# A change to a kernel

A Trainium2 kernel in Tile for eight cores. Each change is traced through the code before it is run; then its result is given, and at the end why.

## The reference

~~~python
import numpy as np
import jax
import jax.numpy as jnp
def _softmax(x, axis=-1):
    return jax.nn.softmax(x, axis=axis)
def _gelu(x):
    return jax.nn.gelu(x, approximate=True)
def _silu(x):
    return jax.nn.silu(x)
def _sigmoid(x):
    return jax.nn.sigmoid(x)
def _layernorm(x, axis=-1, eps=1e-5):
    m = jnp.mean(x, axis=axis, keepdims=True)
    v = jnp.var(x, axis=axis, keepdims=True)
    return (x - m) / jnp.sqrt(v + eps)
def _scatter_add(tgt, idx, src, axis=0):
    return tgt.at[idx].add(src)
def _segment_sum(src, seg, n):
    return jax.ops.segment_sum(src, seg, n)
kernel_name = 'mk_conv_seq_d2_conv_nchw256_57440d'
def setup_float32(seed: int = 0):
    np.random.seed(seed)
    _w = jnp.asarray
    def _rec_inputs():
        import jax
        import jax.numpy as jnp
        _gk = jax.random.key(0)
        x = -0.0002928 + 1 * jax.random.normal(jax.random.fold_in(_gk, 1), (4, 256, 64, 64), jnp.float32)
        return x
    x = _rec_inputs()
    def _L0_conv_setup():
        import jax, jax.numpy as jnp
        import numpy as np
        B, C, W, H = (4, 256, 64, 64)
        D = C // 8
        key = jax.random.key(0)
        k1, k2, k3, k4, k5 = jax.random.split(key, 5)
        return {'x': jax.random.normal(k1, (B, C, W, H), dtype=jnp.float32), 'q_weight': jax.random.normal(k2, (D, C), dtype=jnp.float32) * 0.05, 'k_weight': jax.random.normal(k3, (D, C), dtype=jnp.float32) * 0.05, 'v_weight': jax.random.normal(k4, (C, C), dtype=jnp.float32) * 0.05, 'gamma': jax.random.normal(k5, (1,), dtype=jnp.float32)}
    _L0_conv_all = _L0_conv_setup()
    _L0_conv_in = {k: v for k, v in _L0_conv_all.items() if k in ('q_weight', 'k_weight', 'v_weight', 'gamma', )}
    del _L0_conv_all
    def _L1_conv_setup():
        import jax, jax.numpy as jnp
        import numpy as np
        key = jax.random.key(0)
        ks = jax.random.split(key, 6)
        B, C, W, H = (4, 256, 64, 64)
        Ci = C // 8
        s = 0.05
        return {'x': jax.random.normal(ks[0], (B, C, W, H), dtype=jnp.float32), 'wf': jax.random.normal(ks[1], (Ci, C), dtype=jnp.float32) * s, 'bf': jnp.zeros((Ci,), dtype=jnp.float32), 'wg': jax.random.normal(ks[2], (Ci, C), dtype=jnp.float32) * s, 'bg': jnp.zeros((Ci,), dtype=jnp.float32), 'wh': jax.random.normal(ks[3], (Ci, C), dtype=jnp.float32) * s, 'bh': jnp.zeros((Ci,), dtype=jnp.float32), 'wv': jax.random.normal(ks[4], (C, Ci), dtype=jnp.float32) * s, 'bv': jnp.zeros((C,), dtype=jnp.float32), 'gamma': jax.random.normal(ks[5], (1,), dtype=jnp.float32) * 0.1}
    _L1_conv_all = _L1_conv_setup()
    _L1_conv_in = {k: v for k, v in _L1_conv_all.items() if k in ('wf', 'bf', 'wg', 'bg', 'wh', 'bh', 'wv', 'bv', 'gamma', )}
    del _L1_conv_all
    return {
        "x": x,
        "L0_conv_q_weight": _L0_conv_in["q_weight"],
        "L0_conv_k_weight": _L0_conv_in["k_weight"],
        "L0_conv_v_weight": _L0_conv_in["v_weight"],
        "L0_conv_gamma": _L0_conv_in["gamma"],
        "L1_conv_wf": _L1_conv_in["wf"],
        "L1_conv_bf": _L1_conv_in["bf"],
        "L1_conv_wg": _L1_conv_in["wg"],
        "L1_conv_bg": _L1_conv_in["bg"],
        "L1_conv_wh": _L1_conv_in["wh"],
        "L1_conv_bh": _L1_conv_in["bh"],
        "L1_conv_wv": _L1_conv_in["wv"],
        "L1_conv_bv": _L1_conv_in["bv"],
        "L1_conv_gamma": _L1_conv_in["gamma"],
    }
def reference_float32(x, L0_conv_q_weight, L0_conv_k_weight, L0_conv_v_weight, L0_conv_gamma, L1_conv_wf, L1_conv_bf, L1_conv_wg, L1_conv_bg, L1_conv_wh, L1_conv_bh, L1_conv_wv, L1_conv_bv, L1_conv_gamma):
    import jax
    import jax.numpy as jnp
    def _L0_conv_ref(x, q_weight, k_weight, v_weight, gamma):
        import jax, jax.numpy as jnp
        import numpy as np
        B, C, W, H = (4, 256, 64, 64)
        D = C // 8
        b, c, w, h = x.shape
        n = w * h
        xf = x.reshape(b, c, n)
        q = jnp.einsum('dc,bcn->bdn', q_weight, xf)
        k = jnp.einsum('dc,bcn->bdn', k_weight, xf)
        v = jnp.einsum('oc,bcn->bon', v_weight, xf)
        energy = jnp.einsum('bdi,bdj->bij', q, k)
        attn = jax.nn.softmax(energy, axis=-1)
        out = jnp.einsum('bcj,bij->bci', v, attn)
        out = out.reshape(b, c, w, h)
        return gamma[0] * out + x
    def _L1_conv_ref(x, wf, bf, wg, bg, wh, bh, wv, bv, gamma):
        import jax, jax.numpy as jnp
        import numpy as np
        B, C, W, H = x.shape
        N = W * H
        xf = x.reshape(B, C, N)
        f = jnp.einsum('bcn,oc->bon', xf, wf) + bf[:, None]
        g = jnp.einsum('bcn,oc->bon', xf, wg) + bg[:, None]
        h = jnp.einsum('bcn,oc->bon', xf, wh) + bh[:, None]
        logits = jnp.einsum('bcq,bck->bqk', f, g)
        attn = jax.nn.softmax(logits, axis=-1)
        x0 = jnp.einsum('bck,bqk->bcq', h, attn)
        v = jnp.einsum('bcn,oc->bon', x0, wv) + bv[:, None]
        v = v.reshape(B, C, W, H)
        return v * gamma[0] + x
    def _gn(v, G=32, eps=1e-5):
        B_, C_, H_, W_ = v.shape
        g = v.reshape(B_, G, C_ // G, H_, W_)
        m = jnp.mean(g, axis=(2, 3, 4), keepdims=True)
        s = jnp.var(g, axis=(2, 3, 4), keepdims=True)
        return ((g - m) / jnp.sqrt(s + eps)).reshape(v.shape)
    def _ln_c(v, eps=1e-6):
        m = jnp.mean(v, axis=1, keepdims=True)
        s = jnp.var(v, axis=1, keepdims=True)
        return (v - m) / jnp.sqrt(s + eps)
    def _ln_t(v, eps=1e-5):
        m = jnp.mean(v, axis=-1, keepdims=True)
        s = jnp.var(v, axis=-1, keepdims=True)
        return (v - m) / jnp.sqrt(s + eps)
    def _to_tokens(v):
        B_, C_, H_, W_ = v.shape
        return v.reshape(B_, C_, H_ * W_).transpose(0, 2, 1)
    def _from_tokens(t, like):
        B_, C_, H_, W_ = like.shape
        return t.transpose(0, 2, 1).reshape(B_, C_, H_, W_)
    x = _L0_conv_ref(x, L0_conv_q_weight, L0_conv_k_weight, L0_conv_v_weight, L0_conv_gamma)
    x = _L1_conv_ref(x, L1_conv_wf, L1_conv_bf, L1_conv_wg, L1_conv_bg, L1_conv_wh, L1_conv_bh, L1_conv_wv, L1_conv_bv, L1_conv_gamma)
    return x
_drawn_inputs = setup_float32
def setup_float32(seed=0):
    import zlib
    import numpy as np
    out = dict(_drawn_inputs(seed))
    spreads = {'L1_conv_bf': (0.0, 0.8),
     'L1_conv_bg': (0.0, 0.8),
     'L1_conv_bh': (0.0, 0.8),
     'L1_conv_bv': (0.0, 0.8)}
    factors = {'L1_conv_wf': 6.906, 'L1_conv_wg': 6.792, 'L1_conv_wh': 6.804, 'L1_conv_wv': 6.628}
    for name, (base, spread) in spreads.items():
        noise = np.random.default_rng([zlib.crc32(name.encode()), seed]).standard_normal(out[name].shape)
        drawn = base * np.exp(spread * noise) if base else spread * noise
        out[name] = jnp.asarray(drawn.astype(out[name].dtype))
    for name, factor in factors.items():
        out[name] = (out[name] * factor).astype(out[name].dtype)
    return out
def setup_inputs():
    return {k: jnp.asarray(v).astype(jnp.bfloat16) for k, v in setup_float32(0).items()}
def reference(**inputs):
    out = reference_float32(**{k: v.astype(jnp.float32) for k, v in inputs.items()})
    return jax.tree.map(lambda v: v.astype(jnp.bfloat16), out)
~~~

## The kernel

This version passes the check below.

~~~python
import concourse.bass as bass
import concourse.tile as tile
from concourse import mybir
from concourse.masks import make_identity
from concourse.libnrt import (
    PhysicalAddress,
    get_dma_mask_from_physical,
    logical_to_physical_core_id,
)
F32 = mybir.dt.float32
BF16 = mybir.dt.bfloat16
F16 = mybir.dt.float16
AF = mybir.ActivationFunctionType
OP = mybir.AluOpType
AX = mybir.AxisListType
ET = mybir.EngineType
HALF = 2048
QC = 256
NCH = HALF // QC
MS = 4096.0
PIECE = 512
def input_shard_spec():
    return {"x": (("core_a", "core_b"), None, None, None)}
def kernel(tc, ins, outs):
    nc = tc.nc
    out = outs[0].rearrange("b (t p) h w -> p b t (h w)", p=128)
    x = ins["x"].rearrange("b (t p) h w -> p (b t) (h w)", p=128)
    import contextlib
    with contextlib.ExitStack() as es:
        const = es.enter_context(tc.sbuf_pool(name="const", bufs=1))
        work = es.enter_context(tc.sbuf_pool(name="work", bufs=2))
        ppool = es.enter_context(tc.sbuf_pool(name="pp", bufs=4))
        ps_s = es.enter_context(tc.psum_pool(name="ps_s", bufs=2))
        ps_b = es.enter_context(tc.psum_pool(name="ps_b", bufs=1))
        scratch = {"tags": [0, 1, 2, 3], "n": 0}
        def bank(shape, dt, name, tag=None):
            if tag is None:
                tag = scratch["tags"][scratch["n"] % len(scratch["tags"])]
                scratch["n"] += 1
            return ps_b.tile(shape, dt, name=name, tag=f"b{tag}")
        pid = nc.sync.partition_id()
        half = pid % 2
        identb = const.tile([128, 128], BF16, name="identb")
        identh = const.tile([128, 128], F16, name="identh")
        make_identity(nc, identb[:])
        make_identity(nc, identh[:])
        xsb = const.tile([128, 2, 2 * HALF], BF16, name="xsb")
        qk_nat = const.tile([64, 256], BF16, name="qk_nat")
        fgh_nat = const.tile([96, 256], BF16, name="fgh_nat")
        wv_nat = const.tile([128, 2, 256], BF16, name="wv_nat")
        wv1_nat = const.tile([128, 2, 32], BF16, name="wv1_nat")
        nc.scalar.dma_start(out=qk_nat[0:32], in_=ins["L0_conv_q_weight"][:, :])
        nc.scalar.dma_start(out=qk_nat[32:64], in_=ins["L0_conv_k_weight"][:, :])
        nc.scalar.dma_start(
            out=wv_nat[:],
            in_=ins["L0_conv_v_weight"][:, :].rearrange("(t p) c -> p t c", p=128),
        )
        for j in range(2):
            for h, off in ((0, half * HALF), (1, (1 - half) * HALF)):
                nc.sync.dma_start(
                    out=xsb[:, :, h * HALF + j * 1024 : h * HALF + (j + 1) * 1024],
                    in_=x[:, :, bass.ds(off + j * 1024, 1024)],
                )
        for i, w in enumerate(["wf", "wg", "wh"]):
            nc.sync.dma_start(
                out=fgh_nat[32 * i : 32 * i + 32], in_=ins["L1_conv_" + w][:, :]
            )
        nc.sync.dma_start(
            out=wv1_nat[:],
            in_=ins["L1_conv_wv"][:, :].rearrange("(t p) c -> p t c", p=128),
        )
        gam0 = const.tile([128, 1], BF16, name="gam0")
        gam1 = const.tile([128, 1], BF16, name="gam1")
        nc.sync.dma_start(
            out=gam0[:], in_=ins["L0_conv_gamma"][:].unsqueeze(0).to_broadcast([128, 1])
        )
        nc.sync.dma_start(
            out=gam1[:], in_=ins["L1_conv_gamma"][:].unsqueeze(0).to_broadcast([128, 1])
        )
        bcol = const.tile([128, 4], BF16, name="bcol")
        nc.gpsimd.memset(bcol[:], 0.0)
        nc.sync.dma_start(out=bcol[0:32, 0:1], in_=ins["L1_conv_bf"][:].unsqueeze(1))
        nc.sync.dma_start(out=bcol[64:96, 0:1], in_=ins["L1_conv_bf"][:].unsqueeze(1))
        nc.sync.dma_start(out=bcol[0:32, 1:2], in_=ins["L1_conv_bg"][:].unsqueeze(1))
        nc.sync.dma_start(out=bcol[0:32, 2:3], in_=ins["L1_conv_bh"][:].unsqueeze(1))
        bv_row = const.tile([1, 256], BF16, name="bv_row")
        nc.sync.dma_start(out=bv_row[:], in_=ins["L1_conv_bv"][:].unsqueeze(0))
        gam = const.tile([128, 2], F32, name="gam")
        bias = const.tile([128, 2], F32, name="bias")
        kbias = const.tile([128, 1], F32, name="kbias")
        nc.vector.memset(kbias[:], 0.0)
        nc.vector.memset(kbias[32:33, :], MS)
        nc.vector.memset(kbias[96:97, :], MS)
        bh = const.tile([32, 1], BF16, name="bh")
        def small_vectors():
            nc.vector.tensor_copy(gam[:, 0:1], gam0[:])
            nc.vector.tensor_copy(gam[:, 1:2], gam1[:])
            nc.vector.tensor_copy(bias[:], bcol[:, 0:2])
            nc.vector.memset(bias[32:33, 1:2], MS)
            nc.vector.tensor_copy(bh[:], bcol[0:32, 2:3])
        flag_i = const.tile([1, 1], mybir.dt.int32, name="flag_i")
        ident1 = const.tile([128, 128], F32, name="ident1")
        nc.gpsimd.tensor_copy(ident1[:], identb[:])
        ones = const.tile([128, 1], BF16, name="ones")
        nc.vector.memset(ones[:], 1.0)
        wq = const.tile([128, 2, 128], BF16, name="wq")
        wk = const.tile([128, 2, 192], BF16, name="wk")
        wf = const.tile([128, 2, 128], BF16, name="wf")
        wg = const.tile([128, 2, 128], BF16, name="wg")
        wh = const.tile([128, 2, 32], BF16, name="wh")
        wvT = const.tile([128, 2, 256], BF16, name="wvT")
        wv1 = const.tile([33, 256], F16, name="wv1")
        wv1b = const.tile([32, 256], BF16, name="wv1b")
        qa = const.tile([128, HALF], F16, name="qa")
        ka = const.tile([128, HALF], F16, name="ka")
        sq = const.tile([128, 2, HALF], BF16, name="sq")
        va = const.tile([128, 32, 258], F16, name="va")
        fa = const.tile([128, HALF], F16, name="fa")
        ga = const.tile([128, HALF], F16, name="ga")
        ha = const.tile([128, 32, 34], F16, name="ha")
        y16 = const.tile([128, 2, HALF], F16, name="y16")
        mxall = const.tile([128, 16, 8], F32, name="mxall")
        mx0 = const.tile([128, 16, 8], F32, name="mx0")
        mcol = [const.tile([128, 2, 128], F16, name=f"mcol{i}") for i in range(2)]
        gbuf = const.tile([128, 4, 8, 2, PIECE], BF16, name="gbuf")
        for t in (wq, wk, wf, wg):
            nc.vector.memset(t[:], 0.0)
        nc.gpsimd.memset(va[:, :, 256:257], 1.0)
        for t in mcol:
            nc.gpsimd.memset(t[:], 0.0)
        nc.gpsimd.memset(ga[64:128, :], 0.0)
        nc.gpsimd.memset(ga[96:97, :], MS)
        nc.gpsimd.memset(ha[:, :, 32:34], 1.0)
        def clamp_copy(eng, dst, src):
            eng(dst, src)
        def wt_qk():
            pt = bank([128, 2, 64], BF16, "pt")
            for c in range(2):
                nc.tensor.transpose(
                    pt[:, c, :], qk_nat[:, c * 128 : c * 128 + 128], identb[0:64, 0:64]
                )
            nc.vector.tensor_copy(wq[:, :, 0:32], pt[:, :, 0:32])
            nc.vector.tensor_copy(wq[:, :, 64:96], pt[:, :, 0:32])
            nc.vector.tensor_copy(wk[:, :, 64:96], pt[:, :, 32:64])
        def wt_v():
            pt = bank([128, 2, 256], BF16, "pt")
            for c in range(2):
                for o in range(2):
                    nc.tensor.transpose(
                        pt[:, c, o * 128 : o * 128 + 128],
                        wv_nat[:, o, c * 128 : c * 128 + 128],
                        identb[:],
                    )
            nc.scalar.copy(wvT[:], pt[:])
        def wt_l1():
            pt = bank([128, 2, 96], BF16, "pt")
            for c in range(2):
                nc.tensor.transpose(
                    pt[:, c, :], fgh_nat[:, c * 128 : c * 128 + 128], identb[0:96, 0:96]
                )
            nc.vector.tensor_copy(wf[:, :, 0:32], pt[:, :, 0:32])
            nc.vector.tensor_copy(wf[:, :, 64:96], pt[:, :, 0:32])
            nc.vector.tensor_copy(wg[:, :, 0:32], pt[:, :, 32:64])
            nc.vector.tensor_copy(wh[:], pt[:, :, 64:96])
            pt = bank([32, 256], BF16, "pt")
            for c in range(2):
                nc.tensor.transpose(pt[:, c * 128 : c * 128 + 128], wv1_nat[:, c, :], identb[:])
            nc.vector.tensor_copy(wv1[0:32, :], pt[:])
            nc.vector.tensor_copy(wv1b[:], pt[:])
            pb = bank([1, 256], F32, "pb")
            nc.tensor.matmul(pb[:], bh[:], wv1b[:], start=True, stop=True)
            nc.vector.tensor_tensor(wv1[32:33, :], pb[:], bv_row[:], OP.add)
        def proj_q(j):
            js = slice(j * 512, j * 512 + 512)
            pq = ps_s.tile([128, 512], F32, name="pq", tag="s")
            for c in range(2):
                nc.tensor.matmul(pq[:], wq[:, c, :], xsb[:, c, js], start=(c == 0), stop=(c == 1))
            nc.vector.tensor_copy(qa[:, js], pq[:])
            nc.vector.tensor_tensor(sq[:, 0, js], qa[:, js], qa[:, js], OP.mult)
        def proj_k(j):
            js = slice(j * 512, j * 512 + 512)
            pk = ps_s.tile([128, 512], F32, name="pk", tag="s")
            for h in range(2):
                for c in range(2):
                    nc.tensor.matmul(
                        pk[:],
                        wk[:, c, 64:192] if h == 0 else wk[:, c, 0:128],
                        xsb[:, c, h * HALF + j * 512 : h * HALF + j * 512 + 512],
                        start=(h == 0 and c == 0), stop=(h == 1 and c == 1),
                    )
            nc.scalar.activation(ka[:, js], pk[:], AF.Identity, bias=kbias[:])
            nc.vector.tensor_tensor(sq[:, 1, js], ka[:, js], ka[:, js], OP.mult)
        vorder = [t for j in range(16) for t in (j, 16 + j)]
        def proj_v(i):
            pv = bank([128, 2, 256], F32, "pv")
            t0, t1 = vorder[2 * i], vorder[2 * i + 1]
            for k, t in enumerate((t0, t1)):
                for c in range(2):
                    nc.tensor.matmul(
                        pv[:, k, :], xsb[:, c, t * 128 : t * 128 + 128], wvT[:, c, :],
                        start=(c == 0), stop=(c == 1),
                    )
            eng = nc.vector.tensor_copy if i in (5, 8, 10, 12, 14) else nc.scalar.copy
            eng(va[:, bass.ds(t0, 2, step=16), 0:256], pv[:])
        def norms1():
            pn = bank([128, 2, 16], F32, "pn")
            pn2 = bank([128, 16], F32, "pn2")
            for t in range(16):
                ts = slice(t * 128, t * 128 + 128)
                for dst, a, r in ((pn[:, 0], 0, 0), (pn[:, 1], 1, 0), (pn2[:], 1, 64)):
                    nc.tensor.matmul(
                        dst[:, t : t + 1], sq[r : r + 32, a, ts], ones[r : r + 32, :],
                        start=True, stop=True,
                    )
            nm = work.tile([128, 3], F32, name="nm")
            nc.vector.reduce_max(nm[:, 0:2], pn[:], axis=AX.X)
            nc.vector.reduce_max(nm[:, 2:3], pn2[:], axis=AX.X)
            nc.vector.tensor_tensor(nm[:, 1:2], nm[:, 1:2], nm[:, 2:3], OP.max)
            return nm
        def norms2(nm):
            pr = bank([1, 2, 128], F32, "prn")
            for k in range(2):
                nc.tensor.transpose(pr[:, k, :], nm[:, k : k + 1], ident1[:])
            n2 = work.tile([1, 2], F32, name="n2")
            nc.vector.reduce_max(n2[:], pr[:], axis=AX.X)
            fl = work.tile([1, 1], F32, name="fl")
            nc.vector.tensor_tensor(fl[:], n2[:, 0:1], n2[:, 1:2], OP.mult)
            nc.vector.tensor_scalar(flag_i[:], fl[:], 3600.0, None, OP.is_gt)
        def max_half(qt, kt, mx, t, jk, r):
            pm = bank([128, 512], F32, "pm")
            nc.tensor.matmul(
                pm[:],
                qt[64 * r : 64 * r + 64, t * 128 : t * 128 + 128],
                kt[64 * r : 64 * r + 64, jk * 512 : jk * 512 + 512],
                start=True, stop=True,
            )
            nc.vector.reduce_max(mx[:, t, 2 * jk + r : 2 * jk + r + 1], pm[:], axis=AX.X)
        def max_rows(qt, mx, c):
            mc = mcol[c % 2]
            mm = work.tile([128, 2], F32, name="mm", tag="mm", bufs=2)
            nc.vector.reduce_max(mm[:], mx[:, 2 * c : 2 * c + 2, :], axis=AX.X)
            nc.vector.tensor_scalar(
                mc[:, :, bass.ds(32, 2, step=64)],
                mm[:].unsqueeze(2).to_broadcast([128, 2, 2]),
                -1.0 / MS, None, OP.mult,
            )
        def max_rows2(qt, c, tag=None):
            mc = mcol[c % 2]
            pr = bank([128, 2, 128], F16, "pr", tag)
            for t in range(2):
                nc.tensor.transpose(pr[:, t, :], mc[:, t, :], identh[:])
            for r in (32, 96):
                nc.vector.tensor_copy(
                    qt[r : r + 1, c * QC : c * QC + QC],
                    pr[r : r + 1, :, :].rearrange("p a b -> p (a b)"),
                )
        stiles, ptiles, accs = {}, {}, {}
        def S(L, c, j):
            qt, kt = ((qa, ka), (fa, ga))[L]
            s = ps_s.tile([128, 2, 2, QC], F32, name="s", tag="s")
            for jj in range(2):
                for r in range(2):
                    k0 = (2 * j + jj) * 128
                    nc.tensor.matmul(
                        s[:, r, jj, :],
                        kt[64 * r : 64 * r + 64, k0 : k0 + 128],
                        qt[64 * r : 64 * r + 64, c * QC : c * QC + QC],
                        start=True, stop=True,
                    )
            p = ppool.tile([128, 2, 2, QC], BF16, name="p", tag="p")
            nc.scalar.activation(p[:], s[:], AF.Exp)
            ptiles[L, c, j] = p
        def PV(L, c, j):
            vt, nv = ((va, 257), (ha, 33))[L]
            if j == 0 and L == 0:
                accs[L, c] = [
                    bank([128, nv], F32, f"acc{t}", 2 * (c % 2) + t) for t in range(2)
                ]
            elif j == 0:
                both = bank([128, 2, 64], F32, "both", c % 2)
                accs[L, c] = [both[:, t, 0:nv] for t in range(2)]
            acc, p = accs[L, c], ptiles.pop((L, c, j))
            for t in range(2):
                for r in range(2):
                    for jj in range(2):
                        nc.tensor.matmul(
                            acc[t][:],
                            p[:, r, jj, t * 128 : t * 128 + 128],
                            vt[:, 16 * r + 2 * j + jj, 0:nv],
                            start=(j == 0 and r == 0 and jj == 0 and (L == 0 or t == 0)),
                            stop=(j == 7 and r == 1 and jj == 1),
                            **({} if L == 0 else dict(skip_group_check=True)),
                        )
        def norm_out(L, c):
            acc = accs.pop((L, c))
            nv = (256, 33)[L]
            os = []
            for t in range(2):
                rc = work.tile([128, 1], F32, name="rc", tag="rc", bufs=4)
                nc.vector.reciprocal(rc[:], acc[t][:, 256 - 224 * L : 257 - 224 * L])
                o = work.tile([128, nv], F16, name=f"o{L}", tag=f"o{L}", bufs=4)
                nc.vector.tensor_scalar(
                    o[:], acc[t][:, 0:nv], rc[:], gam[:, L : L + 1], OP.mult, OP.mult
                )
                os.append(o)
            return os
        def y_part(c, os):
            cs = slice(c * QC, c * QC + QC)
            pT = bank([128, 2, QC], F16, "pT")
            for t in range(2):
                for h in range(2):
                    nc.tensor.transpose(
                        pT[:, h, t * 128 : t * 128 + 128],
                        os[t][:, h * 128 : h * 128 + 128], identh[:],
                    )
            nc.vector.tensor_tensor(y16[:, :, cs], pT[:], xsb[:, :, cs], OP.add)
        def fgh_part(c):
            cs = slice(c * QC, c * QC + QC)
            pf = bank([128, 2, QC], F32, "pf")
            for w, k in ((wf, 0), (wg, 1)):
                for h in range(2):
                    nc.tensor.matmul(
                        pf[:, k, :], w[:, h, :], y16[:, h, cs], start=(h == 0), stop=(h == 1)
                    )
            ph = bank([128, 2, 32], F32, "ph")
            for t in range(2):
                for h in range(2):
                    q0 = c * QC + t * 128
                    nc.tensor.matmul(
                        ph[:, t, :], y16[:, h, q0 : q0 + 128], wh[:, h, :],
                        start=(h == 0), stop=(h == 1),
                    )
            nc.vector.tensor_scalar(ga[0:64, cs], pf[0:64, 1, :], bias[0:64, 1:2], None, OP.add)
            nc.vector.tensor_scalar(fa[:, cs], pf[:, 0, :], bias[:, 0:1], None, OP.add)
            nc.vector.tensor_copy(ha[:, 2 * c : 2 * c + 2, 0:32], ph[:])
        order = es.enter_context(
            tc.manual_schedule(engines={ET.PE, ET.Activation, ET.DVE})
        )
        wt_qk()
        wt_v()
        for j in (0, 1):
            proj_q(j)
        for j in (0, 1):
            proj_k(j)
        for j in (2, 3):
            proj_q(j)
        for i in range(4):
            proj_v(i)
        for j in (2, 3):
            proj_k(j)
        for i in range(4, 7):
            proj_v(i)
        nm = norms1()
        for i in range(7, 10):
            proj_v(i)
        norms2(nm)
        for i in range(10, 16):
            proj_v(i)
        small_vectors()
        wt_l1()
        unsafe = nc.values_load(flag_i[:])
        with tc.If(unsafe > 0):
            for c in range(NCH):
                for t in (2 * c, 2 * c + 1):
                    for jk in range(4):
                        for r in range(2):
                            max_half(qa, ka, mx0, t, jk, r)
                max_rows(qa, mx0, c)
                max_rows2(qa, c)
        with tc.collective(
            replica_groups=[list(range(8))], shared_outs=[ga[:], ha[:], gbuf[:]], sems=8
        ) as cc:
            xs, outsem = cc.sems[0:4], cc.sems[4:8]
            def exchange(i):
                gs = slice(i * 512, i * 512 + 512)
                for arm in tc.SwitchCoreId([ET.Pool], n=128):
                    me = arm.pa
                    to = PhysicalAddress.from_phys(me.phys ^ 1)
                    mask = get_dma_mask_from_physical(me.phys, me.phys ^ 1)
                    kw = dict(
                        remote_sem=xs[i], pid=to.pnc, routing_id=to.rid, dma_engine_mask=mask
                    )
                    cc.remote_dma(ga[64:96, gs], ga[0:32, gs], **kw)
                    cc.remote_dma(
                        ha[:, 16 + 4 * i : 20 + 4 * i, :].rearrange("p a b -> p (a b)"),
                        ha[:, 4 * i : 4 * i + 4, :].rearrange("p a b -> p (a b)"),
                        **kw,
                    )
                cc.wait_inc(xs[i], 32, acquire=[ga[64:96, gs], ha[:, 16 + 4 * i : 20 + 4 * i, :]])
            todo = []
            done = set()
            def more(step, tiles, groups):
                for t in tiles:
                    for g in groups:
                        todo.extend((step, t, g, r) for r in range(2))
            now = {"pe": 0.0, "dve": 0.0}
            def cost(pe, dve):
                now["pe"] += pe
                now["dve"] = max(now["dve"], now["pe"]) + dve if dve else now["dve"]
            def next_pair(step):
                if todo and todo[0][0] <= step and now["dve"] <= now["pe"]:
                    for _ in range(2):
                        u = todo.pop(0)[1:]
                        done.add(u)
                        max_half(fa, ga, mxall, *u)
                    cost(0.27, 1.2)
            S(0, 0, 0)
            S(0, 0, 1)
            pend = None
            for c in range(NCH):
                scratch["tags"] = [2 - 2 * (c % 2), 3 - 2 * (c % 2)]
                for j in range(8):
                    PV(0, c, j)
                    cost(1.06, 0)
                    if j + 2 < 8:
                        S(0, c, j + 2)
                    elif c + 1 < NCH:
                        S(0, c + 1, j - 6)
                    cost(0.27, 0)
                    k = 8 * c + j
                    if pend is not None and j == 1:
                        y_part(c - 1, pend)
                        cost(0.53, 0.35)
                    elif pend is not None and j == 2:
                        fgh_part(c - 1)
                        cost(0.6, 1.0)
                        pend = None
                        g = c // 2
                        if c % 2 == 0:
                            exchange(g - 1)
                            more(k + 1, range(2 * c - 2, 2 * c), range(g - 1))
                            more(k + 4, range(2 * c), [g - 1])
                        else:
                            more(k + 1, range(2 * c - 2, 2 * c), range(g))
                    elif j:
                        next_pair(k)
                cost(0, 1.2)
                pend = norm_out(0, c)
            y_part(NCH - 1, pend)
            fgh_part(NCH - 1)
            exchange(3)
            more(0, range(2 * NCH - 2, 2 * NCH), range(3))
            def left(c):
                return [
                    (t, k, r)
                    for k in range(4) for t in (2 * c, 2 * c + 1) for r in range(2)
                    if (t, k, r) not in done
                ]
            def x0_part(os, tag):
                px = bank([33, QC], F16, "px", tag)
                for t in range(2):
                    nc.tensor.transpose(px[:, t * 128 : t * 128 + 128], os[t][:], identh[:])
                x0 = work.tile([33, QC], F16, name="x0", tag="x0")
                nc.vector.tensor_copy(x0[:], px[:])
                return x0
            ots = {}
            def out_part(c, x0, tag):
                i = c // 2
                if c % 2 == 0:
                    ots[i] = work.tile([128, 2, PIECE], BF16, name="ot", tag="ot", bufs=2)
                ot = ots[i]
                po = bank([128, 2, QC], F32, "po", tag)
                for h in range(2):
                    nc.tensor.matmul(
                        po[:, h, :], wv1[:, h * 128 : h * 128 + 128], x0[:], start=True, stop=True
                    )
                o0 = (c % 2) * QC
                nc.vector.tensor_tensor(
                    ot[:, :, o0 : o0 + QC], po[:], y16[:, :, c * QC : c * QC + QC], OP.add
                )
                if c % 2 == 0:
                    return
                nc.sync.dma_start(out=out[:, 0, :, i * PIECE : i * PIECE + PIECE], in_=ot[:])
                for arm in tc.SwitchCoreId([ET.Pool, ET.SP], n=256):
                    lg, node = arm.logical, arm.node_id_4
                    root = logical_to_physical_core_id(lg - lg % 8, node)
                    if lg % 8 == 0:
                        inc = 0
                        for r in range(1, 8):
                            src = logical_to_physical_core_id(lg + r, node)
                            inc += get_dma_mask_from_physical(src, root).bit_count()
                        cc.wait_inc(outsem[i], inc, acquire=[gbuf[:, i]])
                        for r in range(1, 8):
                            n0 = (r % 2) * HALF + i * PIECE
                            nc.sync.dma_start(
                                out=out[:, r // 2, :, n0 : n0 + PIECE], in_=gbuf[:, i, r]
                            )
                    else:
                        to = PhysicalAddress.from_phys(root)
                        cc.remote_dma(
                            gbuf[:, i, lg % 8].rearrange("p a b -> p (a b)"),
                            ot[:].rearrange("p a b -> p (a b)"),
                            remote_sem=outsem[i],
                            pid=to.pnc, routing_id=to.rid,
                            dma_engine_mask=get_dma_mask_from_physical(arm.pa.phys, root),
                        )
            scratch["tags"] = [2, 3]
            fill, fill_due = [], {}
            small = [0]
            def pair(p):
                for u in p:
                    max_half(fa, ga, mxall, *u)
                cost(0.27, 1.2)
            def rows(c):
                max_rows(fa, mxall, c)
                cost(0, 0.35)
            def rows2(c):
                max_rows2(fa, c, small[0])
                cost(0.1, 0.6)
            for _ in range(3):
                if todo:
                    now["pe"] = now["dve"]
                    next_pair(0)
            for c in range(NCH):
                us = left(c)
                fill += [lambda p=us[i : i + 2]: pair(p) for i in range(0, len(us), 2)]
                fill += [lambda c=c: rows(c), lambda c=c: rows2(c)]
                if c == 0:
                    for f in fill:
                        f()
                    fill = []
                fill_due[c] = len(fill)
            S(1, 0, 0)
            S(1, 0, 1)
            pend = None
            x0 = None
            ndone = 0
            now = {"pe": 0.0, "dve": 0.0}
            for c in range(NCH):
                small[0] = (c + 1) % 2
                for j in range(8):
                    k = 8 * c + j
                    start = now["pe"]
                    if j == 6 and c + 1 < NCH:
                        while ndone < fill_due[c + 1]:
                            fill[ndone]()
                            ndone += 1
                    if j + 2 < 8:
                        S(1, c, j + 2)
                    elif c + 1 < NCH:
                        S(1, c + 1, j - 6)
                    PV(1, c, j)
                    cost(0.6, 0)
                    if pend is not None and j == 2:
                        x0 = x0_part(pend, (c + 1) % 2)
                        cost(0.15, 0.3)
                    elif pend is not None and j == 4:
                        out_part(c - 1, x0, (c + 1) % 2)
                        cost(0.3, 0.65)
                        pend = None
                    if ndone < len(fill) and now["dve"] <= now["pe"] + 0.1:
                        fill[ndone]()
                        ndone += 1
                    now["pe"] = max(now["pe"], start + 0.93)
                pend = norm_out(1, c)
                cost(0, 0.9)
            out_part(NCH - 1, x0_part(pend, 0), 0)
~~~

## The check

Each version is built for the chip and then run in the instruction-level simulator with its race detector on. The run must end, and the outputs must be finite and agree with the reference within bounds. A version can fail by a data race, a semaphore race, a deadlock, NaN or inf, wrong values, a read of memory that it has not written, or a refusal by the build. The simulator fills memory that was never written with NaN and refuses most reads of bytes that still belong to an earlier tile. Tile gives a tile its slot at its first write; tiles of one tag take their slots in the order in which the code first writes them, while other ready work may be reordered; a deadlock over slots is found when the kernel is built. The race detector takes semaphore waits and drains, with what follows from them, as order. Queue order serves between TensorE's matmuls and transposes, except in the row-tile case below; on another engine it does not order a compute instruction's write after an earlier compute instruction's read, whatever the distance. It also counts as data races, when nothing orders them, two engines on one PSUM bank and 32-partition quadrant, reads included; two matmuls from different row tiles of one tiling mode into one bank and quadrant; and two Pool instructions in which different Q7 cores both read or both write the same 16 partitions, the cores being counted from each operand's start partition. A wait on an engine's compute instruction covers its earlier compute instructions. Most reads of SBUF or PSUM bytes last written under another tensor's name are refused, padding included.

## Change 1, to the kernel above

~~~diff
--- before.py
+++ after.py
@@ -121,13 +121,11 @@
         y16 = const.tile([128, 2, HALF], F16, name="y16")
         mxall = const.tile([128, 16, 8], F32, name="mxall")
         mx0 = const.tile([128, 16, 8], F32, name="mx0")
-        mcol = [const.tile([128, 2, 128], F16, name=f"mcol{i}") for i in range(2)]
+        mcol = const.tile([128, NCH, 2, 2], F16, name="mcol")
         gbuf = const.tile([128, 4, 8, 2, PIECE], BF16, name="gbuf")
         for t in (wq, wk, wf, wg):
             nc.vector.memset(t[:], 0.0)
         nc.gpsimd.memset(va[:, :, 256:257], 1.0)
-        for t in mcol:
-            nc.gpsimd.memset(t[:], 0.0)
         nc.gpsimd.memset(ga[64:128, :], 0.0)
         nc.gpsimd.memset(ga[96:97, :], MS)
         nc.gpsimd.memset(ha[:, :, 32:34], 1.0)
@@ -235,25 +233,17 @@
                 start=True, stop=True,
             )
             nc.vector.reduce_max(mx[:, t, 2 * jk + r : 2 * jk + r + 1], pm[:], axis=AX.X)
-        def max_rows(qt, mx, c):
-            mc = mcol[c % 2]
+        def max_rows(qt, mx, c, lo, hi, mc):
             mm = work.tile([128, 2], F32, name="mm", tag="mm", bufs=2)
-            nc.vector.reduce_max(mm[:], mx[:, 2 * c : 2 * c + 2, :], axis=AX.X)
-            nc.vector.tensor_scalar(
-                mc[:, :, bass.ds(32, 2, step=64)],
-                mm[:].unsqueeze(2).to_broadcast([128, 2, 2]),
-                -1.0 / MS, None, OP.mult,
-            )
-        def max_rows2(qt, c, tag=None):
-            mc = mcol[c % 2]
-            pr = bank([128, 2, 128], F16, "pr", tag)
+            nc.vector.reduce_max(mm[:], mx[:, 2 * c : 2 * c + 2, lo:hi], axis=AX.X)
+            nc.vector.tensor_scalar(mc, mm[:], -1.0 / MS, None, OP.mult)
             for t in range(2):
-                nc.tensor.transpose(pr[:, t, :], mc[:, t, :], identh[:])
-            for r in (32, 96):
-                nc.vector.tensor_copy(
-                    qt[r : r + 1, c * QC : c * QC + QC],
-                    pr[r : r + 1, :, :].rearrange("p a b -> p (a b)"),
-                )
+                q0 = c * QC + t * 128
+                for r in (32, 96):
+                    nc.sync.dma_start(
+                        out=qt[r : r + 1, q0 : q0 + 128].rearrange("o (p z) -> o p z", z=1),
+                        in_=mc[:, t : t + 1],
+                    )
         stiles, ptiles, accs = {}, {}, {}
         def S(L, c, j):
             qt, kt = ((qa, ka), (fa, ga))[L]
@@ -270,26 +260,37 @@
             p = ppool.tile([128, 2, 2, QC], BF16, name="p", tag="p")
             nc.scalar.activation(p[:], s[:], AF.Exp)
             ptiles[L, c, j] = p
-        def PV(L, c, j):
-            vt, nv = ((va, 257), (ha, 33))[L]
-            if j == 0 and L == 0:
-                accs[L, c] = [
-                    bank([128, nv], F32, f"acc{t}", 2 * (c % 2) + t) for t in range(2)
+        def PV0(c, j):
+            if j == 0:
+                accs[0, c] = [
+                    bank([128, 257], F32, f"acc{t}", 2 * (c % 2) + t) for t in range(2)
                 ]
-            elif j == 0:
-                both = bank([128, 2, 64], F32, "both", c % 2)
-                accs[L, c] = [both[:, t, 0:nv] for t in range(2)]
-            acc, p = accs[L, c], ptiles.pop((L, c, j))
+            acc, p = accs[0, c], ptiles.pop((0, c, j))
             for t in range(2):
                 for r in range(2):
                     for jj in range(2):
                         nc.tensor.matmul(
                             acc[t][:],
                             p[:, r, jj, t * 128 : t * 128 + 128],
-                            vt[:, 16 * r + 2 * j + jj, 0:nv],
-                            start=(j == 0 and r == 0 and jj == 0 and (L == 0 or t == 0)),
+                            va[:, 16 * r + 2 * j + jj, 0:257],
+                            start=(j == 0 and r == 0 and jj == 0),
                             stop=(j == 7 and r == 1 and jj == 1),
-                            **({} if L == 0 else dict(skip_group_check=True)),
+                        )
+        def PV1(c, j, tag, first, last):
+            if first:
+                both = bank([128, 2, 64], F32, "both", tag)
+                accs[1, c] = [both[:, t, 0:33] for t in range(2)] + [both]
+            acc, p = accs[1, c], ptiles.pop((1, c, j))
+            for t in range(2):
+                for r in range(2):
+                    for jj in range(2):
+                        nc.tensor.matmul(
+                            acc[t],
+                            p[:, r, jj, t * 128 : t * 128 + 128],
+                            ha[:, 16 * r + 2 * j + jj, 0:33],
+                            start=(first and r == 0 and jj == 0 and t == 0),
+                            stop=(last and r == 1 and jj == 1),
+                            skip_group_check=True,
                         )
         def norm_out(L, c):
             acc = accs.pop((L, c))
@@ -365,8 +366,7 @@
                     for jk in range(4):
                         for r in range(2):
                             max_half(qa, ka, mx0, t, jk, r)
-                max_rows(qa, mx0, c)
-                max_rows2(qa, c)
+                max_rows(qa, mx0, c, 0, 8, mcol[:, c, 0, :])
         with tc.collective(
             replica_groups=[list(range(8))], shared_outs=[ga[:], ha[:], gbuf[:]], sems=8
         ) as cc:
@@ -393,10 +393,17 @@
                 for t in tiles:
                     for g in groups:
                         todo.extend((step, t, g, r) for r in range(2))
+            small = [0]
             now = {"pe": 0.0, "dve": 0.0}
             def cost(pe, dve):
                 now["pe"] += pe
                 now["dve"] = max(now["dve"], now["pe"]) + dve if dve else now["dve"]
+            early = [0, 1, 2]
+            def rows(c, ph):
+                lo, hi = {"A": (0, 6), "B": (6, 8), "F": (0, 8)}[ph]
+                max_rows(fa, mxall, c, lo, hi, mcol[:, c, int(ph == "B"), :])
+                cost(0, 0.35)
+            rowsdone = set()
             def next_pair(step):
                 if todo and todo[0][0] <= step and now["dve"] <= now["pe"]:
                     for _ in range(2):
@@ -404,13 +411,20 @@
                         done.add(u)
                         max_half(fa, ga, mxall, *u)
                     cost(0.27, 1.2)
+                    for e in early:
+                        if e not in rowsdone and all(
+                            (t, g, r) in done
+                            for t in (2 * e, 2 * e + 1) for g in range(3) for r in range(2)
+                        ):
+                            rowsdone.add(e)
+                            rows(e, "A")
             S(0, 0, 0)
             S(0, 0, 1)
             pend = None
             for c in range(NCH):
                 scratch["tags"] = [2 - 2 * (c % 2), 3 - 2 * (c % 2)]
                 for j in range(8):
-                    PV(0, c, j)
+                    PV0(c, j)
                     cost(1.06, 0)
                     if j + 2 < 8:
                         S(0, c, j + 2)
@@ -440,12 +454,6 @@
             fgh_part(NCH - 1)
             exchange(3)
             more(0, range(2 * NCH - 2, 2 * NCH), range(3))
-            def left(c):
-                return [
-                    (t, k, r)
-                    for k in range(4) for t in (2 * c, 2 * c + 1) for r in range(2)
-                    if (t, k, r) not in done
-                ]
             def x0_part(os, tag):
                 px = bank([33, QC], F16, "px", tag)
                 for t in range(2):
@@ -456,8 +464,9 @@
             ots = {}
             def out_part(c, x0, tag):
                 i = c // 2
-                if c % 2 == 0:
-                    ots[i] = work.tile([128, 2, PIECE], BF16, name="ot", tag="ot", bufs=2)
+                whole = i in ots
+                if not whole:
+                    ots[i] = work.tile([128, 2, PIECE], BF16, name="ot", tag="ot", bufs=4)
                 ot = ots[i]
                 po = bank([128, 2, QC], F32, "po", tag)
                 for h in range(2):
@@ -468,10 +477,10 @@
                 nc.vector.tensor_tensor(
                     ot[:, :, o0 : o0 + QC], po[:], y16[:, :, c * QC : c * QC + QC], OP.add
                 )
-                if c % 2 == 0:
+                if not whole:
                     return
                 nc.sync.dma_start(out=out[:, 0, :, i * PIECE : i * PIECE + PIECE], in_=ot[:])
-                for arm in tc.SwitchCoreId([ET.Pool, ET.SP], n=256):
+                for arm in tc.SwitchCoreId([ET.Pool], n=256):
                     lg, node = arm.logical, arm.node_id_4
                     root = logical_to_physical_core_id(lg - lg % 8, node)
                     if lg % 8 == 0:
@@ -482,7 +491,7 @@
                         cc.wait_inc(outsem[i], inc, acquire=[gbuf[:, i]])
                         for r in range(1, 8):
                             n0 = (r % 2) * HALF + i * PIECE
-                            nc.sync.dma_start(
+                            nc.gpsimd.dma_start(
                                 out=out[:, r // 2, :, n0 : n0 + PIECE], in_=gbuf[:, i, r]
                             )
                     else:
@@ -495,63 +504,112 @@
                             dma_engine_mask=get_dma_mask_from_physical(arm.pa.phys, root),
                         )
             scratch["tags"] = [2, 3]
-            fill, fill_due = [], {}
-            small = [0]
-            def pair(p):
-                for u in p:
-                    max_half(fa, ga, mxall, *u)
-                cost(0.27, 1.2)
-            def rows(c):
-                max_rows(fa, mxall, c)
-                cost(0, 0.35)
-            def rows2(c):
-                max_rows2(fa, c, small[0])
-                cost(0.1, 0.6)
-            for _ in range(3):
-                if todo:
-                    now["pe"] = now["dve"]
-                    next_pair(0)
-            for c in range(NCH):
-                us = left(c)
-                fill += [lambda p=us[i : i + 2]: pair(p) for i in range(0, len(us), 2)]
-                fill += [lambda c=c: rows(c), lambda c=c: rows2(c)]
-                if c == 0:
-                    for f in fill:
-                        f()
-                    fill = []
-                fill_due[c] = len(fill)
-            S(1, 0, 0)
-            S(1, 0, 1)
-            pend = None
-            x0 = None
-            ndone = 0
-            now = {"pe": 0.0, "dve": 0.0}
-            for c in range(NCH):
-                small[0] = (c + 1) % 2
-                for j in range(8):
-                    k = 8 * c + j
-                    start = now["pe"]
-                    if j == 6 and c + 1 < NCH:
-                        while ndone < fill_due[c + 1]:
-                            fill[ndone]()
-                            ndone += 1
-                    if j + 2 < 8:
-                        S(1, c, j + 2)
-                    elif c + 1 < NCH:
-                        S(1, c + 1, j - 6)
-                    PV(1, c, j)
-                    cost(0.6, 0)
-                    if pend is not None and j == 2:
-                        x0 = x0_part(pend, (c + 1) % 2)
+            segs = [(c, "A") for c in early]
+            segs += [(3, "F"), (2, "B"), (4, "F"), (0, "B"), (5, "F"), (1, "B"), (6, "F"), (7, "F")]
+            steps = []
+            for i, (c, ph) in enumerate(segs):
+                js = {"A": range(6), "B": range(6, 8), "F": range(8)}[ph]
+                for j in js:
+                    steps.append((i, c, ph, j, j == js[0], j == js[-1]))
+            saved, wts = {}, {}
+            def weights(c):
+                d = work.tile([128, 2], F32, name="d", tag="d")
+                e = work.tile([128, 2, 2], F32, name="e", tag="e")
+                w = const.tile([128, 2, 2], F32, name=f"w{c}")
+                nc.vector.tensor_tensor(d[:], mcol[:, c, 0, :], mcol[:, c, 1, :], OP.subtract)
+                for k, sc in ((0, -MS), (1, MS)):
+                    nc.vector.tensor_scalar(e[:, k, :], d[:], sc, 0.0, OP.mult, OP.min)
+                cost(0, 0.3)
+                wts[c] = w
+                return lambda: nc.scalar.activation(w[:], e[:], AF.Exp)
+            def prescale(c):
+                for t in range(2):
+                    nc.vector.tensor_scalar(
+                        saved[c][:, t, :], saved[c][:, t, :], wts[c][:, 0, t : t + 1], None, OP.mult
+                    )
+                cost(0, 0.25)
+            def save(c):
+                both = accs.pop((1, c))[2]
+                saved[c] = const.tile([128, 2, 33], F32, name=f"saved{c}")
+                nc.vector.tensor_copy(saved[c][:], both[:, :, 0:33])
+                cost(0, 0.2)
+            def merge(c):
+                acc = accs.pop((1, c))
+                os = []
+                for t in range(2):
+                    u = work.tile([128, 33], F32, name="u", tag="u", bufs=4)
+                    nc.vector.scalar_tensor_tensor(
+                        u[:], acc[t], wts[c][:, 1, t : t + 1], saved[c][:, t, :], OP.mult, OP.add
+                    )
+                    rc = work.tile([128, 1], F32, name="rc", tag="rc", bufs=4)
+                    nc.vector.reciprocal(rc[:], u[:, 32:33])
+                    o = work.tile([128, 33], F16, name="o1", tag="o1", bufs=4)
+                    nc.vector.tensor_scalar(o[:], u[:], rc[:], gam[:, 1:2], OP.mult, OP.mult)
+                    os.append(o)
+                cost(0, 0.9)
+                return os
+            later = []
+            def rows_b(c, k):
+                rows(c, "B")
+                act = weights(c)
+                later.append((k + 2, act))
+                later.append((k + 4, lambda: prescale(c)))
+            fill = []
+            first = {i: k for k, (i, c, ph, j, f, l) in reversed(list(enumerate(steps)))}
+            first = {}
+            for k, st in enumerate(steps):
+                first.setdefault(st[0], k)
+            for i, (c, ph) in enumerate(segs):
+                gs = {"A": range(3), "B": range(3, 4), "F": range(4)}[ph]
+                us = [(t, g) for g in gs for t in (2 * c, 2 * c + 1) if (t, g, 0) not in done]
+                due = first[i] - 6
+                if ph == "A" and c in rowsdone:
+                    continue
+                def pair(k, u):
+                    for r in range(2):
+                        max_half(fa, ga, mxall, *u, r)
+                    cost(0.27, 1.2)
+                fill += [(due, lambda k, u=u: pair(k, u)) for u in us]
+                if ph == "B":
+                    fill.append((due, lambda k, c=c: rows_b(c, k)))
+                else:
+                    fill.append((due, lambda k, c=c, ph=ph: rows(c, ph)))
+            while fill and fill[0][0] < 0:
+                fill.pop(0)[1](-1)
+            S(1, steps[0][1], steps[0][3])
+            S(1, steps[1][1], steps[1][3])
+            now["pe"] = now["dve"] = 0.0
+            for k, (i, c, ph, j, fst, lst) in enumerate(steps):
+                start = now["pe"]
+                small[0] = (i + 1) % 2
+                while fill and fill[0][0] <= k:
+                    fill.pop(0)[1](k)
+                if k + 2 < len(steps):
+                    S(1, steps[k + 2][1], steps[k + 2][3])
+                PV1(c, j, i % 2, fst, lst)
+                cost(0.6, 0)
+                for e in [e for e in later if e[0] <= k]:
+                    later.remove(e)
+                    e[1]()
+                if fill and now["dve"] <= now["pe"] + 0.1:
+                    fill.pop(0)[1](k)
+                now["pe"] = max(now["pe"], start + 0.93)
+                if lst and ph == "A":
+                    save(c)
+                elif lst:
+                    os = merge(c) if ph == "B" else norm_out(1, c)
+                    if ph == "F":
+                        cost(0, 0.9)
+                    def tail1(k, c=c, os=os):
+                        x0 = x0_part(os, small[0])
                         cost(0.15, 0.3)
-                    elif pend is not None and j == 4:
-                        out_part(c - 1, x0, (c + 1) % 2)
+                        later.append((k + 2, lambda: tail2(c, x0)))
+                    def tail2(c, x0):
+                        out_part(c, x0, small[0])
                         cost(0.3, 0.65)
-                        pend = None
-                    if ndone < len(fill) and now["dve"] <= now["pe"] + 0.1:
-                        fill[ndone]()
-                        ndone += 1
-                    now["pe"] = max(now["pe"], start + 0.93)
-                pend = norm_out(1, c)
-                cost(0, 0.9)
-            out_part(NCH - 1, x0_part(pend, 0), 0)
+                    if k + 1 == len(steps):
+                        out_part(c, x0_part(os, small[0]), small[0])
+                    else:
+                        later.append((k + 2, lambda k=k, f=tail1: f(k + 2)))
+            for e in later:
+                e[1]()
~~~

### Trace

1. The diff, hunk by hunk.
- `mcol` becomes one F16 tile `[128, NCH, 2, 2]`; two padded tiles and their memsets go.
- `max_rows` takes a column range `lo:hi` and a destination. The PE transposes and row copies of `max_rows2` become four `nc.sync.dma_start` writes into rows 32 and 96 of `qt`.
- `PV` splits into `PV0` and `PV1(c, j, tag, first, last)`.
- The `If` body calls the new `max_rows`.
- `early`, `rows` with phases A/B/F, and a rows hook in `next_pair` are added.
- `left` goes. `ot` gets 4 slots. The output switch covers Pool only, and its loads move to `nc.gpsimd`.
- Layer 1 is split into segments: chunks 0, 1, 2 run A (j 0..5) and later B (j 6..7), merged through `weights`, `prescale`, `save` and `merge`; the others run F.

2. Space. `mcol` shrinks by about 1 KiB, `ot` grows by 2 × 2048 B, and `saved*`, `w*`, `d`, `e`, `u` are a few hundred bytes each. `gbuf` at 65,536 B, `va` at 16,512 B and the rest come to roughly 150 KiB, well under 208 KiB.

3. The row DMA. The source `mc[:, t : t + 1]` is 128 partitions of one F16. The destination `qt[r : r + 1, q0 : q0 + 128]`, viewed as `o p z`, is 128 elements of one partition. Both sides are 128 two-byte runs with no cast, so plain HWDGE serves. The destination's partition comes from dim 0 alone. `mc` is fully written by `tensor_scalar` before the DMA, and Tile supplies that wait. The shape pair [1,128,1] against [128,1] holds equal element counts; whether the builder demands equal ranks is not visible.

4. Does a row write overtake readers? Program order gives Tile the write-after-read edge from the `S` matmuls to the DMA. The question is whether `rows_b(2)` can be emitted before the A segment of chunk 2 has issued its `S` calls, or before `save(2)`.
- How many pairs are done early? Five `next_pair` slots exist per chunk. Chunk 2 does 2, chunk 3 finishes its 4, chunk 4 does at most 4, chunk 5 does 5, chunk 6 does 5, and chunk 7 does 5. At most, group 2 of tile 0 is reached, so `rowsdone` stays empty.
- Fill then starts with A(0): one or two pairs and its row, due −6, run first. A(1) is due 0, A(2) due 6, F(3) due 12 and B(2) due 20.
- Running the cost counters: A(1) is forced at k=0, A(2) pairs go at k=3 and 5, with its row at 6. F(3) starts near k=7 and is finished by force at 12. B(2) pairs fall near k=15 to 17, and its row near 18 to 20.
- The last A(2) `S` goes out at k=15, and `save(2)` at k=17. `prescale` comes four steps after the row. The emission order closes, and B(0) and B(1) come much later.

5. Do the columns match the keys? `j` covers 256 keys per half, so j 0..5 are keys 0..1535, which are groups 0..2 and `mxall` columns 0..5. Columns 6 and 7 are group 3, j 6..7. The ranges `(0, 6)` and `(6, 8)` fit.

6. What does `max_half` measure in phase B? It multiplies `qt[64 * r : 64 * r + 64, ...]` by `kt[64 * r : 64 * r + 64, ...]`, which includes rows 32 and 96. `ga[32]` is MS through `memset(bias[32:33, 1:2], MS)`, and `ga[96]` is MS by memset. The passing code measured every group of a chunk while `fa[32]` was still 0. Here `rows(c, "A")` stores −m_A/MS in `fa` rows 32 and 96 first. Group 3 is never put into `todo`, so for chunks 0..2 it is always measured after that write. `mxall[..., 6:8]` therefore holds max(s_B − m_A), not max s_B.

7. Does the merge absorb it? Let M = maxB − m_A. `mcol[:, c, 1]` becomes −M/MS and B's `S` applies shift M, since the DMA overwrites the row rather than adding. `weights` uses d = (M − m_A)/MS, giving exp(min(m_A − M, 0)) for A and exp(min(M − m_A, 0)) for B. That is algebraically consistent for any M, so only range matters. The largest exponent in B is maxB − M = m_A: instead of 0, the top key gets exp(m_A).

8. How big is m_A? `wf` has standard deviation about 0.05 × 6.906 = 0.345, and over 256 channels of roughly unit y, f has about 5.5; g is similar. A 32-term product has standard deviation near 5.5 × 5.5 × 5.66 ≈ 170, so a row's maximum over 3072 keys is some 300 to 600. exp overflows fp32 and bf16 near 88.7. `nc.scalar.activation(p[:], s[:], AF.Exp)` thus yields inf in `p` for the B tiles. The Trainium skill says exp has a per-function result for +Inf input (after the affine), which does not bring a finite large argument back in range.

9. Downstream: inf times `ha` values of both signs makes inf or NaN in `both`. In `merge`, B's weight is exp(maxB − 2·m_A), which underflows to 0, and 0 × inf is NaN. The reciprocal and the output follow.

10. Remaining places, briefly. `PV1` keeps a single start at `t == 0` in the shared bank, which clears the bits for both column groups; t=1 finds them clear and overwrites. Tags alternate `i % 2`, and `x0_part`/`out_part` take the other tag after the old accumulator was read. `save` copies only written columns 0:33. `scalar_tensor_tensor` has one PSUM tensor. Pool waits `outsem[i]` before its own DMA reads `gbuf`; each piece has its own semaphore and `ot` slot. Pieces end in order 1, 2, 0, 3 on every core.

11. Weighing: synchronisation, banks and space look ordered. The certain fault on every schedule is step 6: group 3 is scored against an already shifted query row, so B's exponent reaches m_A in the hundreds. It should first show as inf from the Exp of the first B segment, chunk 2, then NaN at the merge. The lesser risk is a shape refusal for the row DMA.

Verdict before the run: it produces NaN or inf (chance of passing: 6 in 100).

### Result

The version produced NaN or inf.

~~~text
concourse.bass_interp.WorkerFailure: Worker process crashed during simulation: 1 (exit code 1), 2 (exit code 1), 5 (exit code 1), 6 (exit code 1), 7 (exit code 1), 8 (exit code 1)
Worker 1 raised bass_rust.NonfiniteError: dt.float32@s_3779_set:[[1024, 128], [1, 1024]]_acted has 61275 nonfinite elements, 46.749114990234375%
(The other workers' errors are in this exception's `raised`, and on stderr.)
~~~

## Trying a fix

Step 6 found it: worker 1's `_acted` tensor, 128 × 1024, is the size of one Exp over `s`; 61275 of 131072 elements are nonfinite. A repair can score group 3 without rows 32 and 96; `max_half` is the one place serving both layers.

~~~diff
--- before.py
+++ after.py
@@ -229,6 +229,6 @@
             nc.tensor.matmul(
                 pm[:],
-                qt[64 * r : 64 * r + 64, t * 128 : t * 128 + 128],
-                kt[64 * r : 64 * r + 64, jk * 512 : jk * 512 + 512],
+                qt[64 * r : 64 * r + 32, t * 128 : t * 128 + 128],
+                kt[64 * r : 64 * r + 32, jk * 512 : jk * 512 + 512],
                 start=True, stop=True,
             )
~~~

All 32 feature products lie in rows 0:32 and 64:96, so the maximum is raw whether or not the shift row is written. Operands still start at partitions 0 and 64, as in `norms1`, and a DVE read separates the uses of each bank. No space is added. Recounted, `rows_b(2)` comes at step 19, after chunk 2's last A `S` at 15. The merge, the row DMAs and the output switch, never reached with finite values, remain the risk. Chance of passing: 84 in 100.

The patched version passed the check.

The pass confirms that unshifted scoring keeps the Exps finite and that the merge's output agrees; the patched version was not run on a chip. The patch cures the fault and gives up nothing of the change. The forecast's "never reached with finite values" is false of "the row DMAs": phase A's come before any B `S`. The pass does not show whether the `If` arm in layer 0, which also calls `max_half`, was taken.

## Why change 1 failed

The deciding rule is in the code: a segment's shift must not lie more than about 88 below its own raw maximum, or Exp overflows. Before the change rows 32 and 96 of a chunk's queries held only the zeros that `fgh_part` writes there until all its groups had been scored, so the 64-row contraction added zero times `MS`.

On a chip the same fp32 overflow would occur, so a run there would be harmed.

The trace in hindsight. Step 6 decided it, and step 7 carried it to the top exponent m_A; both hold when redone, as do `d` and the two weights. Two side remarks are loose: step 1 calls the output switch's DMAs loads, but they store `gbuf` to `out`, and step 2's few hundred bytes each is too much for `w*`, `d` and `e`, which hold 8 to 16 bytes per partition.

Step 4 recounts: two `next_pair` trips in chunk 2, four in chunks 3 and 4, five in 5, 6 and 7, ending on group 2 of tile 0. With the `cost` counters run through, the pairs of B(2) fall at k=15 and 17 and its row at k=19, after `save(2)` at 17.

Step 8's size of m_A was an estimate; the overflow bears out only that it exceeds the range of exp. Step 9's NaN in `merge` was not run, since the simulator stopped at Exp. The row DMA's shape, left open in steps 3 and 11, was not refused: the failing version was built and simulated as far as the Exp, and the patched version passed with it.

To carry over. When a running-maximum shift is stored in extra contraction rows of the query operand and scoring is split into phases, check that each maximum taken after those rows are written leaves them out of its matmul or has the shift added back; otherwise a maximum of already shifted scores is used as a raw one.
